# A change to a kernel

A Trainium2 kernel in raw Bass for eight cores. Each change is traced through the code before it is run; then its result is given, and at the end why.

## The inputs

From the reference program:

~~~python
kernel_name = 'mk_seq_postln_d1_jaxref_4096_993f40'
def setup_inputs(seed: int = 0):
    np.random.seed(seed)
    _w = jnp.asarray
    def _L0_attn_setup():
        import jax, jax.numpy as jnp
        import numpy as np
        import math
        HIDDEN = 4096
        N_HEADS = 32
        N_KV_HEADS = 8
        HEAD_DIM = HIDDEN // N_HEADS
        GROUPS = N_HEADS // N_KV_HEADS
        ROPE_THETA = 10000.0
        TOKEN_BUDGET = 128
        INIT_BUDGET = 128
        RECENT_BUDGET = 128
        CHUNK = 16
        B, S = (1, 2048)
        def _rotate_half(x):
            x1, x2 = jnp.split(x, 2, axis=-1)
            return jnp.concatenate([-x2, x1], axis=-1)
        def _rope(seq_len, dtype):
            inv_freq = 1.0 / ROPE_THETA ** (jnp.arange(0, HEAD_DIM, 2, dtype=jnp.float32) / HEAD_DIM)
            freqs = jnp.arange(seq_len, dtype=jnp.float32)[:, None] * inv_freq[None, :]
            emb = jnp.concatenate([freqs, freqs], axis=-1)
            return (jnp.cos(emb).astype(dtype), jnp.sin(emb).astype(dtype))
        key = jax.random.key(seed)
        ks = jax.random.split(key, 5)
        sc = 0.02
        return {'hidden_states': jax.random.normal(ks[0], (B, S, HIDDEN), dtype=jnp.float32), 'wq': jax.random.normal(ks[1], (N_HEADS * HEAD_DIM, HIDDEN), dtype=jnp.float32) * sc, 'wk': jax.random.normal(ks[2], (N_KV_HEADS * HEAD_DIM, HIDDEN), dtype=jnp.float32) * sc, 'wv': jax.random.normal(ks[3], (N_KV_HEADS * HEAD_DIM, HIDDEN), dtype=jnp.float32) * sc, 'wo': jax.random.normal(ks[4], (HIDDEN, N_HEADS * HEAD_DIM), dtype=jnp.float32) * sc}
    _L0_attn_in = _L0_attn_setup()
    def _L0_ffn_setup():
        import jax, jax.numpy as jnp
        import numpy as np
        BATCH, SEQ, D = (2, 2048, 4096)
        K, TOPK, RANK = (64, 16, 16)
        ALPHA = 32.0
        SCALING = ALPHA / RANK
        key = jax.random.key(seed)
        k1, k2, k3, k4 = jax.random.split(key, 4)
        x = jax.random.normal(k1, (BATCH, SEQ, D), dtype=jnp.float32)
        A = jax.random.normal(k2, (K, RANK, D), dtype=jnp.float32) * 0.02
        B = jax.random.normal(k3, (K, D, RANK), dtype=jnp.float32) * 0.02
        Wr = jax.random.normal(k4, (K, D), dtype=jnp.float32) * 0.02
        return {'x': x, 'A': A, 'B': B, 'Wr': Wr}
    _L0_ffn_in = _L0_ffn_setup()
    _d = {
        "L0_attn_hidden_states": _L0_attn_in["hidden_states"],
        "L0_attn_wq": _L0_attn_in["wq"],
        "L0_attn_wk": _L0_attn_in["wk"],
        "L0_attn_wv": _L0_attn_in["wv"],
        "L0_attn_wo": _L0_attn_in["wo"],
        "L0_ffn_A": _L0_ffn_in["A"],
        "L0_ffn_B": _L0_ffn_in["B"],
        "L0_ffn_Wr": _L0_ffn_in["Wr"],
    }
    _x0 = _d["L0_attn_hidden_states"]
    _d["L0_attn_hidden_states"] = jax.random.normal(jax.random.fold_in(jax.random.key(seed), 1), (4, 2048, 4096), dtype=_x0.dtype)
    del _x0
    return _d
~~~

## The kernel

This version passes the check below. Parts that the changes do not touch are left out, as marked.

~~~python
import numpy as np
import contextlib
import concourse.bass as bass
import concourse.mybir as mybir
from concourse.bass_utils import run_bass_kernel_spmd
F32 = mybir.dt.float32
BF16 = mybir.dt.bfloat16
AF = mybir.ActivationFunctionType
ALU = mybir.AluOpType
AX = mybir.AxisListType
NEG = -1e30
D = 4096
HD = 128
NH = 32
NKV = 8
S = 2048
NUNIT = 8
OWN = 1024
SCALE = 1.0 / float(np.sqrt(HD))
ORDER = [7, 0, 6, 1, 5, 2, 4, 3]
NSTEP = NH * NUNIT
def _unit(n):
    return ORDER[n % NUNIT]
def _halves(i):
    return [min(1024, 256 * (i + 1) - 1024 * a) for a in range(1 if i < 4 else 2)]
def _mids(i):
    if i == 0:
        return []
    return [(0, 2 * i)] if i <= 4 else [(0, 8), (8, 2 * i - 8)]
def _sums(counts):
    return [0] + np.cumsum(counts).tolist()
HALF = _sums([len(_halves(_unit(n))) for n in range(NSTEP)])
MULT = _sums([len(_mids(_unit(n))) for n in range(NSTEP)])
MASKED = _sums([1 if _unit(n) else 0 for n in range(NSTEP)])
def _items(q):
    return [("K", 0)] + [("Q", 0)] * (q % 2) + [("K", 1)] + [("V", x) for x in range(4)]
ITEMS = [(q, kind, x) for q in range(4) for kind, x in _items(q)]
NFIRST = len(ITEMS)
FIRST_ROPES = [item for item in ITEMS if item[1] != "V"]
FIRST_BANK = {("K", 0): 0, ("K", 1): 1, ("Q", 0): 2, ("V", 0): 4, ("V", 1): 5, ("V", 2): 6, ("V", 3): 7}
def _jobs():
    jobs = []
    for g in range(NKV):
        if g > 1:
            jobs += [("K", g, q, 6 * g) for q in range(4)]
        if g > 0:
            jobs += [("V", g, q, 6 * g + 1) for q in range(4)]
        for x in range(4):
            if g or x:
                jobs += [("Q", 4 * g + x, hf, 6 * g + 2 + x) for hf in range(2)]
    return jobs
JOBS = _jobs()
ROPES = [len(FIRST_ROPES) + k for k in _sums([1 if kind != "V" else 0 for kind, g, x, b in JOBS])]
VALS = _sums([1 if kind == "V" else 0 for kind, g, x, b in JOBS])
NBLOCK = 48
RING = [b for b in range(4, NBLOCK) if b != 6]
BLOCK_END = {b: j for j, (kind, g, x, b) in enumerate(JOBS)}
Q_READY = {g: ROPES[j + 1] for j, (kind, g, x, b) in enumerate(JOBS) if kind == "Q" and x == 1}
Q_READY[0] = len(FIRST_ROPES)
PER_HEAD = [4, 3, 3, 3] + [4] * (NH - 4)
def _count(kind):
    return 128 if kind == "V" else 32
FEED_SHARE = {7: 5.0, 0: 1.7, 6: 4.2, 1: 2.5, 5: 3.8, 2: 2.9, 4: 3.4, 3: 3.3}
def _plan():
# ... lines 65 to 69 left out
    for n in range(NSTEP + 3):
        row = [0, 0]
        if n < NSTEP:
            jobs_here = PER_HEAD[n // NUNIT]
            for p in range(2):
# ... lines 75 to 83 left out
                if j == len(JOBS) and not tail and ends[j - 1] < (n, p):
                    rots[j - 1] = (n, p)
                    row[p] += 1
                    tail = True
        feed.append(row)
    return feed, ends, rots
FEED, JOB_END, ROT_AT = _plan()
LAST_JOB = JOB_END[len(JOBS) - 1][0]
NSPILL = 28
PART_FROM = 241
def _part_plan():
# ... lines 95 to 98 left out
    for n in slots:
        for p in range(2):
            target += FEED_SHARE[_unit(n)] / total / 2
            upto = min(NUNIT * NSPILL, int(round(target * NUNIT * NSPILL)))
            for k in range(done, upto):
                if k % NSPILL == NSPILL - 1:
                    ends[k // NSPILL] = (n, p)
            feed[n][p] = upto - done
            done = upto
    return feed, ends
PART_FEED, PART_END = _part_plan()
def _jobs_at(table, n, p, kinds):
    return [j for j in range(len(JOBS)) if table[j] == (n, p) and JOBS[j][0] in kinds]
def _transposes():
    order = [("x", u, g) for u in (0, 1) for g in range(4)]
    for u in range(NUNIT):
        order += [("x", u + 2, g) for g in range(4) if u + 2 < NUNIT]
        if u:
            order.append(("h", u - 1, 0))
    order.append(("h", NUNIT - 1, 0))
    return {key: k for k, key in enumerate(order)}
TT = _transposes()
class Tensors:
    pass
def _drams(nc):
    t = Tensors()
    din = lambda n, sh, dt=F32: nc.dram_tensor(n, sh, dt, kind="ExternalInput").ap()
    t.xo = din("xo", [OWN, D])
    t.xk = din("xk", [4, 128, 32 * 512])
    t.wall = din("wall", [NBLOCK, 128, 32 * 128])
    t.wop = din("wop", [32, 128, 8 * 512])
    t.ap = din("ap", [8, 128, 4 * 1024])
    t.wrp = din("wrp", [128, 32 * 64])
    t.bp = din("bp", [8, 128, D])
    t.cosp = din("cosp", [HD, S])
    t.sinp = din("sinp", [HD, S])
    t.cneg0 = din("cneg0", [128, 128], BF16)
    t.cneg = din("cneg", [128, 128], BF16)
    t.tri = din("tri", [128, 128], BF16)
    t.initm = din("initm", [128, 128], BF16)
    t.ident = din("ident", [128, 128], BF16)
    t.rotPT = din("rotPT", [128, 128], BF16)
    t.y = nc.dram_tensor("y", [OWN, D], F32, kind="ExternalOutput").ap()
    t.oscr = nc.dram_tensor("oscr", [128, NUNIT, NH, 128], BF16, kind="Internal").ap()
    t.x1scr = nc.dram_tensor("x1scr", [OWN, D], F32, kind="Internal").ap()
    t.abscr = nc.dram_tensor("abscr", [16, 128, D], BF16, kind="Internal").ap()
    return t
def _allocate(nc, t):
    keep = contextlib.ExitStack()
    sb = lambda n, sh, dt: keep.enter_context(nc.sbuf_tensor(n, sh, dt))
    t.identb = sb("identb", [128, 128], BF16)
    with contextlib.ExitStack() as s:
        sb = lambda n, sh, dt: s.enter_context(nc.sbuf_tensor(n, sh, dt))
# ... lines 152 to 154 left out
        with contextlib.ExitStack() as a:
            a.enter_context(nc.sbuf_tensor("V0skip", [128, 16, 130], BF16))
            t.wq1b = a.enter_context(nc.sbuf_tensor("wq1b", [128, 16 * 128], BF16))
        t.V = [sb(f"V{j}", [128, 16, 130], BF16) for j in range(2)]
        t.Q = [sb(f"Q{j}", [128, OWN], BF16) for j in range(2)]
        with contextlib.ExitStack() as a:
            t.wq1a = a.enter_context(nc.sbuf_tensor("wq1a", [128, 16 * 128], BF16))
# ... lines 162 to 164 left out
        with contextlib.ExitStack() as a:
            t.wq0 = a.enter_context(nc.sbuf_tensor("wq0", [128, 32 * 128], BF16))
            t.wk1 = a.enter_context(nc.sbuf_tensor("wk1", [128, 32 * 128], BF16))
# ... lines 168 to 184 left out
    with contextlib.ExitStack() as s:
        t.pS = [s.enter_context(nc.psum_tensor(f"pS{j}", [128, 1024], F32)) for j in range(2)]
        t.pp = [s.enter_context(nc.psum_tensor(f"pp{j}", [128, 512], F32)) for j in range(2)]
        t.po = [s.enter_context(nc.psum_tensor(f"po{j}", [128, 512], F32)) for j in range(2)]
    with contextlib.ExitStack() as s:
        t.ps = [s.enter_context(nc.psum_tensor(f"ps{j}", [128, 512], F32)) for j in range(8)]
    with contextlib.ExitStack() as s:
        sb = lambda n, sh, dt: s.enter_context(nc.sbuf_tensor(n, sh, dt))
        with contextlib.ExitStack() as a:
            t.OTr = a.enter_context(nc.sbuf_tensor("OTr", [128, NUNIT, NH, 128], BF16))
        with contextlib.ExitStack() as a:
            t.A = [a.enter_context(nc.sbuf_tensor(f"A{j}", [128, 4 * 1024], BF16)) for j in range(8)]
        t.Y = [sb(f"Y{j}", [128, D], F32) for j in range(4)]
        with contextlib.ExitStack() as a:
            t.wo = [a.enter_context(nc.sbuf_tensor(f"wo{j}", [128, 8 * 512], BF16)) for j in range(4)]
        t.B = [sb(f"B{j}", [128, D], BF16) for j in range(4)]
        with contextlib.ExitStack() as a:
            t.part = [a.enter_context(nc.sbuf_tensor(f"part{j}", [128, 512], F32)) for j in range(NUNIT)]
        t.xz = [sb(f"xz{j}", [128, D], F32) for j in range(2)]
        t.z = [sb(f"z{j}", [128, D], BF16) for j in range(NUNIT)]
        t.hgT = [sb(f"hgT{j}", [128, 1024], BF16) for j in range(4)]
        t.wr = sb("wr", [128, 32 * 64], BF16)
        t.bns = sb("bns", [128, 8, 6], F32)
        t.mv = [sb(f"mv{j}", [128, 2], F32) for j in range(2)]
        t.sd = [sb(f"sd{j}", [128, 1], F32) for j in range(2)]
        t.eps = sb("eps", [128, 1], F32)
        t.rstd = [sb(f"rstd{j}", [128, 1], F32) for j in range(2)]
        t.nmr = [sb(f"nmr{j}", [128, 1], F32) for j in range(2)]
        t.R = sb("R", [128, 64], F32)
        t.rep = sb("rep", [128, 64], F32)
        t.t8a = sb("t8a", [128, 8], F32)
        t.t8b = sb("t8b", [128, 8], F32)
        t.ngmr = sb("ngmr", [128, 1], F32)
        t.ee = sb("ee", [128, 64], F32)
        t.g0 = sb("g0", [128, 64], F32)
        t.zg = sb("zg", [128, 1], F32)
        t.rzg = sb("rzg", [128, 1], F32)
        t.G = sb("G", [128, 64], F32)
    t.hg = [t.z[u][:, 0:1024] for u in range(NUNIT)]
    t.hT = [t.hgT[u][:] if u < 4 else t.z[u][:, 1024:2048] for u in range(NUNIT)]
    t.Bp = t.B + t.z[0:4]
    t.yb = [t.Y[u % 4] if u < 6 else t.xz[u % 2] for u in range(NUNIT)]
    with contextlib.ExitStack() as s:
        t.pb = [s.enter_context(nc.psum_tensor(f"pb{j}", [128, 512], F32)) for j in range(8)]
    with contextlib.ExitStack() as s:
        t.ptt = [s.enter_context(nc.psum_tensor(f"ptt{j}", [128, 1024], BF16)) for j in range(2)]
        with contextlib.ExitStack() as a:
            for j in range(2):
                a.enter_context(nc.psum_tensor(f"pskip{j}", [128, 512], F32))
            t.ph = [a.enter_context(nc.psum_tensor(f"ph{j}", [128, 1024], F32)) for j in range(2)]
    keep.close()
SEMS = (
    ["const", "bar", "ones", "cast"]
    + [f"w_in{j}{a}" for j in range(5) for a in "ab"] + [f"xk_in{j}" for j in range(32)] + ["st_mm", "v0_ev"]
    + ["p_mm", "kb_ok", "rot_mm", "m1_ok", "m2_ok", "rope_ok", "v_ev"]
    + ["s_mm", "cm_ok", "t8_ok", "ngm_ok", "m01_ok", "wm_ok", "exp_ok", "p_ok",
       "wn_ok", "n_ok", "pt_in0", "pt_in1", "av_mm", "rz_ok", "o_ev", "ot_tr", "o_out"]
    + [f"ot_in{u}" for u in range(NUNIT)] + ["wp_mm", "wp_ev", "xz_in0", "xz_in1", "wr_in"] + [f"wo_in{j}" for j in range(4)]
    + ["wo_mm", "pc_mm", "w7_mm", "zd_ok", "za_ok"]
    + ["res_ok", "bn_ok", "mv_ok", "eps_ok", "sd_ok", "rstd_ok", "nmr_ok", "x1b_ok", "x1f_ok", "x1_out", "tt_mm", "tt_ev"]
    + [f"a_in{j}" for j in range(8)] + [f"b_in{j}" for j in range(8)] + ["r_mm", "a_mm"]
    + ["rcp_ok", "ga_ok", "gn_ok", "gr_ok", "gb_ok", "ge_ok", "g0_ok", "gz_ok", "g_ok", "hg_ok"]
    + ["b_mm", "zz_ok", "y_ok"] + [f"y_in{j}" for j in range(6)] + [f"y_out{j}" for j in range(4)]
)
CONST_DMAS = 8
def _arrive(eng, s, stage):
    eng.nop().then_inc(s["bar"], 1)
    eng.wait_ge(s["bar"], 5 * stage)
def pe_rotate(te, t, s, r, bank):
    te.wait_ge(s["kb_ok"], r + 1)
    te.matmul(bank[:], t.rotb[:], t.kb[:], start=True, stop=True).then_inc(s["rot_mm"], 1)
def _own(t, x, ch):
    return t.X[:, 2 * x:2 * x + 2, ch, :].rearrange("p a (b c) -> p a b c", c=256)[:, :, :, 128:256]
def pe_start(te, t, s):
    for q in range(4):
        for k in range(8):
            te.wait_ge(s[f"xk_in{8 * q + k}"], 16)
            for kind, x in _items(q):
# ... lines 263 to 283 left out
                if k == 7:
                    ins.then_inc(s["st_mm"], 1)
        for r, item in enumerate(FIRST_ROPES):
            if item[0] == q:
                pe_rotate(te, t, s, r, t.ps[FIRST_BANK[item[1:]]])
def pe_projection(te, t, s):
    for j, (kind, g, x, blk) in enumerate(JOBS):
        bank = t.pp[j % 2]
        place = RING.index(blk) if blk != 3 else 0
# ... lines 293 to 339 left out
def pe_scores(te, t, s, n):
# ... lines 341 to 343 left out
    if n % NUNIT == 0:
        te.wait_ge(s["rope_ok"], Q_READY[h])
    for a, width in enumerate(_halves(i)):
        k = HALF[n] + a
        ps = t.pS[k % 2]
# ... lines 349 to 361 left out
def pe_output(te, t, s, n):
    i, h = _unit(n), n // NUNIT
    te.wait_ge(s[f"pt_in{n % 2}"], 16 * (n // 2 + 1))
    if n % 32 == 0 and n > 0:
        te.wait_ge(s["v_ev"], 4 * (h // 4))
        te.wait_ge(s["ones"], 2)
    if n > 1:
        te.wait_ge(s["o_ev"], n - 1)
    for kt in range(2 * (i + 1)):
        ins = te.matmul(t.po[n % 2][:, 0:129], t.PT[n % 2][:, kt, :],
                        t.V[(h // 4) % 2][:, kt, 0:129], start=(kt == 0), stop=(kt == 2 * i + 1))
    ins.then_inc(s["av_mm"], 1)
def pe_program(te, t, s):
# ... lines 375 to 411 left out
    for u in range(NUNIT):
        te.wait_ge(s["zd_ok" if u % 2 == 0 else "za_ok"], (28 if u % 2 == 0 else 20) + u // 2 + 1)
        for hh in range(NH):
# ... lines 415 to 418 left out
            if hh % 8 == 7 and u in (5, 7):
                if hh == 31:
                    ins.then_inc(s["w7_mm"], 1)
                pe_x1t(te, t, s, (u - 5) // 2, hh // 8)
            elif hh == 31:
                ins.then_inc(s["w7_mm"], 1)
    te.wait_ge(s["wr_in"], 16)
    for u in range(NUNIT):
# ... lines 427 to 431 left out
        for ch in range(32):
            if ch % 8 == 0:
                te.wait_ge(s["tt_ev"], TT["x", u, ch // 8] + 1)
            if u == 0 and ch % 4 == 0:
                te.wait_ge(s[f"a_in{ch // 4}"], 16)
            xt = t.z[u][:, ch * 128:(ch + 1) * 128]
            ar = t.A[ch // 4][:, (ch % 4) * 1024:(ch % 4 + 1) * 1024]
            ins = te.matmul(t.pb[2 + u % 2][:, 0:64], xt, t.wr[:, ch * 64:(ch + 1) * 64],
                            start=(ch == 0), stop=(ch == 31))
            if ch == 31:
                ins.then_inc(s["r_mm"], 1)
            for hf in range(2):
                ins = te.matmul(t.ph[u % 2][:, hf * 512:(hf + 1) * 512], xt, ar[:, hf * 512:(hf + 1) * 512],
                                start=(ch == 0), stop=(ch == 31))
            if ch == 31:
                ins.then_inc(s["a_mm"], 1)
            if ch % 8 == 7 and u + 2 < NUNIT:
                pe_x1t(te, t, s, u + 2, ch // 8)
        if u:
            pe_ht(te, t, s, u - 1)
    for u in range(NUNIT):
        te.wait_ge(s["tt_ev"], TT["h", u, 0] + 1)
        for dt in range(8):
            k = 8 * u + dt
            if k < 2:
                te.wait_ge(s["rcp_ok"], 7 + k)
            elif k < 6:
                te.wait_ge(s["hg_ok"], 7 + (k - 2) // 2)
            else:
                te.wait_ge(s["zz_ok"], k - 5)
            for kr in range(8):
                if k == 0:
                    te.wait_ge(s[f"b_in{kr}"], 16)
                ins = te.matmul(t.pb[2 + k % 6][:], t.hT[u][:, kr * 128:(kr + 1) * 128],
                                t.Bp[kr][:, dt * 512:(dt + 1) * 512], start=(kr == 0), stop=(kr == 7))
            ins.then_inc(s["b_mm"], 1)
            if k == 3:
                pe_ht(te, t, s, NUNIT - 1)
    _arrive(te, s, 2)
def pe_bank(te, t, s, use):
    if use < 2:
        te.wait_ge(s["za_ok"], 24 + use + 1)
    else:
        te.wait_ge(s["tt_ev"], use - 1)
    return t.ptt[use % 2]
def pe_x1t(te, t, s, u, g):
    te.wait_ge(s["x1b_ok"], u + 1)
    bank = pe_bank(te, t, s, TT["x", u, g])
    for k in range(8):
        ins = te.transpose(bank[:, k * 128:(k + 1) * 128], t.z[u][:, (8 * g + k) * 128:(8 * g + k + 1) * 128],
                           t.identb[:])
    ins.then_inc(s["tt_mm"], 1)
def pe_ht(te, t, s, u):
    te.wait_ge(s["hg_ok"], u + 1)
    bank = pe_bank(te, t, s, TT["h", u, 0])
    for k in range(8):
        ins = te.transpose(bank[:, k * 128:(k + 1) * 128], t.hg[u][:, k * 128:(k + 1) * 128], t.identb[:])
    ins.then_inc(s["tt_mm"], 1)
def _own_tokens(table, hf):
    return table[:].rearrange("p (b c) -> p b c", c=256)[:, 4 * hf:4 * hf + 4, 128:256]
def dve_rope(v, t, s, r, kind, g, x, bank, early):
    if kind == "K":
# ... lines 494 to 513 left out
def dve_choose(v, t, s, n):
    i = _unit(n)
    nch = 16 * (i + 1)
    for a, width in enumerate(_halves(i)):
        v.wait_ge(s["s_mm"], HALF[n] + a + 1)
        v.tensor_reduce(t.Cm[:, a * 64:a * 64 + width // 16],
# ... lines 520 to 532 left out
def dve_inverse(v, t, s, n):
    v.wait_ge(s["av_mm"], n + 1)
    if n > 1:
        v.wait_ge(s["o_ev"], n - 1)
    v.reciprocal(t.rz[n % 2][:], t.po[n % 2][:, 128:129]).then_inc(s["rz_ok"], 1)
def dve_mask(v, t, s, n):
    i = _unit(n)
    e = t.E[n % 2]
    v.wait_ge(s["m01_ok"], MASKED[n + 1])
    for kt0, nt in _mids(i):
        v.wait_ge(s["exp_ok"], HALF[n] + 1 if kt0 + nt <= 8 else HALF[n + 1])
        part = e[:, kt0 * 128:(kt0 + nt) * 128].rearrange("p (c k) -> p c k", k=16)
        v.tensor_tensor(part, part, t.M01[:, kt0 * 8:(kt0 + nt) * 8].to_broadcast([128, nt * 8, 16]),
                        ALU.mult).then_inc(s["p_ok"], 1)
def dve_program(v, t, s):
    v.memset(t.V[0][:, :, 128:129], 1.0).then_inc(s["ones"], 1)
    v.wait_ge(s["const"], 16 * CONST_DMAS)
    for r, (q, kind, x) in enumerate(FIRST_ROPES):
        dve_rope(v, t, s, r, kind, x if kind == "K" else 0, q if kind == "K" else q // 2,
                 t.ps[FIRST_BANK[kind, x]], True)
# ... lines 553 to 567 left out
    _arrive(v, s, 1)
    v.memset(t.eps[:], 1e-5).then_inc(s["eps_ok"], 1)
    for u in range(NUNIT):
        v.wait_ge(s["wo_mm"], u + 1)
        v.tensor_tensor(t.z[u][:, 0:512], t.pb[u][:], t.part[u][:], ALU.add).then_inc(s["zd_ok"], 1)
    for dt in range(1, 7):
        for u in range(0, NUNIT, 2):
            v.wait_ge(s["wo_mm"], 8 * dt + u + 1)
            v.tensor_copy(t.z[u][:, dt * 512:(dt + 1) * 512], t.pb[u][:]).then_inc(s["zd_ok"], 1)
    for u in range(4):
        dve_norm1(v, t, s, u)
    for u in range(NUNIT):
        dve_gates(v, t, s, u)
        if u + 4 < NUNIT:
            dve_norm1(v, t, s, u + 4)
    for u in range(NUNIT):
        dve_norm2(v, t, s, u)
    _arrive(v, s, 2)
def dve_stats(v, t, s, k):
    v.wait_ge(s["bn_ok"], 8 * (k + 1))
    v.bn_aggr(t.mv[k % 2][:], t.bns[:].rearrange("p a b -> p (a b)")).then_inc(s["mv_ok"], 1)
    v.wait_ge(s["sd_ok"], k + 1)
    v.reciprocal(t.rstd[k % 2][:], t.sd[k % 2][:]).then_inc(s["rstd_ok"], 1)
    v.wait_ge(s["rstd_ok"], k + 1)
    v.tensor_scalar(t.nmr[k % 2][:], t.mv[k % 2][:, 0:1], t.rstd[k % 2][:, 0:1], -1.0,
                    ALU.mult, ALU.mult).then_inc(s["nmr_ok"], 1)
def dve_norm1(v, t, s, u):
    xz = t.xz[u % 2]
    v.wait_ge(s["za_ok"], 24 + u + 1)
    v.wait_ge(s[f"xz_in{u % 2}"], 16 * (u // 2 + 1))
    v.tensor_tensor(xz[:], xz[:], t.z[u][:], ALU.add).then_inc(s["res_ok"], 1)
    v.wait_ge(s["res_ok"], u + 1)
    if u:
        v.wait_ge(s["mv_ok"], u)
    for c in range(8):
        v.bn_stats(t.bns[:, c, :], xz[:, c * 512:(c + 1) * 512]).then_inc(s["bn_ok"], 1)
    if u >= 2:
        v.wait_ge(s["x1f_ok"], u - 1)
    dve_stats(v, t, s, u)
def dve_gates(v, t, s, u):
    v.wait_ge(s["r_mm"], u + 1)
    v.tensor_copy(t.R[:], t.pb[2 + u % 2][:, 0:64]).then_inc(s["rcp_ok"], 1)
    v.wait_ge(s["rcp_ok"], u + 1)
    v.max(out=t.t8a[:], in_=t.R[:]).then_inc(s["ga_ok"], 1)
    v.wait_ge(s["ga_ok"], u + 1)
    v.tensor_scalar(t.ngmr[:], t.t8a[:, 0:1], -1.0, None, ALU.mult).then_inc(s["gn_ok"], 1)
    v.match_replace(out=t.rep[:], in_to_replace=t.t8a[:], in_values=t.R[:], imm_value=NEG).then_inc(s["gr_ok"], 1)
    v.wait_ge(s["gr_ok"], u + 1)
    v.max(out=t.t8b[:], in_=t.rep[:]).then_inc(s["gb_ok"], 1)
    v.wait_ge(s["gb_ok"], u + 1)
    v.wait_ge(s["ge_ok"], u + 1)
    v.scalar_tensor_tensor(t.g0[:], t.R[:], t.t8b[:, 7:8], t.ee[:], ALU.is_ge, ALU.mult,
                           accum_out=t.zg[:, 0:1]).then_inc(s["g0_ok"], 1)
    v.wait_ge(s["g0_ok"], u + 1)
    v.reciprocal(t.rzg[:], t.zg[:]).then_inc(s["gz_ok"], 1)
    v.wait_ge(s["gz_ok"], u + 1)
    v.tensor_scalar(t.G[:], t.g0[:], t.rzg[:, 0:1], 2.0, ALU.mult, ALU.mult).then_inc(s["g_ok"], 1)
    v.wait_ge(s["g_ok"], u + 1)
    v.wait_ge(s["a_mm"], u + 1)
    v.tensor_tensor(t.hg[u].rearrange("p (k r) -> p k r", r=16),
                    t.ph[u % 2][:].rearrange("p (k r) -> p k r", r=16),
                    t.G[:].to_broadcast([128, 64, 16]), ALU.mult).then_inc(s["hg_ok"], 1)
def dve_norm2(v, t, s, u):
    y = t.yb[u]
    if u < 6:
        v.wait_ge(s[f"y_in{u}"], 16)
    else:
        v.wait_ge(s["x1f_ok"], u + 1)
    v.wait_ge(s["mv_ok"], NUNIT + u)
    for dt in range(8):
        k = 8 * u + dt
        part = y[:, dt * 512:(dt + 1) * 512]
        v.wait_ge(s["b_mm"], k + 1)
        v.tensor_tensor(part, t.pb[2 + k % 6][:], part, ALU.add).then_inc(s["zz_ok"], 1)
        v.wait_ge(s["zz_ok"], k + 1)
        v.bn_stats(t.bns[:, dt, :], part).then_inc(s["bn_ok"], 1)
    if u < 2:
        v.wait_ge(s["x1f_ok"], 7 + u)
    else:
        v.wait_ge(s["y_ok"], u - 1)
    dve_stats(v, t, s, NUNIT + u)
def act_projected(sc, t, s, j):
    kind, g, x, blk = JOBS[j]
    sc.wait_ge(s["p_mm"], j + 1)
    if kind == "V":
        if g >= 2 and x == 0:
            sc.wait_ge(s["av_mm"], 32 * (g - 1))
        sc.copy(t.V[g % 2][:, 4 * x:4 * x + 4, 0:128],
                t.pp[j % 2][:].rearrange("p (b c) -> p b c", c=128)).then_inc(s["v_ev"], 1)
    else:
        act_half(sc, t, s, ROPES[j], t.pp[j % 2])
def act_half(sc, t, s, r, bank):
    if r:
        sc.wait_ge(s["rot_mm"], r)
        sc.wait_ge(s["m1_ok"], r)
    sc.copy(t.kb[:], bank[:]).then_inc(s["kb_ok"], 1)
def act_partial(sc, t, s, u):
    sc.wait_ge(s["wp_mm"], u + 1)
    sc.copy(t.part[u][:], t.pp[(len(JOBS) + u) % 2][:]).then_inc(s["wp_ev"], 1)
def act_exp(sc, t, s, n):
    i = _unit(n)
    sc.wait_ge(s["ngm_ok"], n + 1)
    if n >= 2:
        sc.wait_ge(s[f"pt_in{n % 2}"], 16 * (n // 2))
    for a, width in enumerate(_halves(i)):
        sc.activation(t.E[n % 2][:, a * 1024:a * 1024 + width], t.pS[(HALF[n] + a) % 2][:, 0:width], AF.Exp,
                      bias=t.ngm[n % 2][:, 0:1], scale=SCALE).then_inc(s["exp_ok"], 1)
def act_output(sc, t, s, n):
    i, hh = _unit(n), n // NUNIT
    sc.wait_ge(s["rz_ok"], n + 1)
    if n % 8 == 0 and hh:
        sc.wait_ge(s["ot_tr"], 16 * hh)
    sc.activation(t.Osb[:, i * 128:(i + 1) * 128], t.po[n % 2][:, 0:128], AF.Copy,
                  scale=t.rz[n % 2][:, 0:1]).then_inc(s["o_ev"], 1)
def act_program(sc, t, s):
    for k, (q, kind, x) in enumerate(ITEMS):
        sc.wait_ge(s["st_mm"], k + 1)
        if kind == "V":
# ... lines 686 to 692 left out
            act_partial(sc, t, s, u)
        if n < NSTEP:
            act_exp(sc, t, s, n)
        for j in _jobs_at(JOB_END, n, 1, "KVQ"):
            act_projected(sc, t, s, j)
        for u in [u for u in range(NUNIT) if PART_END[u] == (n, 1)]:
            act_partial(sc, t, s, u)
        if 2 <= n < NSTEP + 2:
            act_output(sc, t, s, n - 2)
    sc.wait_ge(s["o_ev"], NSTEP)
    _arrive(sc, s, 1)
    for dt in range(1, 7):
        for u in range(1, NUNIT, 2):
            sc.wait_ge(s["wo_mm"], 8 * dt + u + 1)
            sc.copy(t.z[u][:, dt * 512:(dt + 1) * 512], t.pb[u][:]).then_inc(s["za_ok"], 1)
    sc.wait_ge(s["eps_ok"], 1)
    for u in range(3):
        act_last(sc, t, s, u)
    act_norm_b(sc, t, s, 0)
    act_norm_f(sc, t, s, 0)
    act_last(sc, t, s, 3)
    act_norm_b(sc, t, s, 1)
    act_norm_f(sc, t, s, 1)
    act_last(sc, t, s, 4)
    for g in range(4):
        act_x1t(sc, t, s, 0, g)
    act_last(sc, t, s, 5)
    act_last(sc, t, s, 6)
    act_norm_b(sc, t, s, 2)
    act_norm_f(sc, t, s, 2)
    for g in range(4):
        act_x1t(sc, t, s, 1, g)
    act_last(sc, t, s, 7)
    for u in range(NUNIT):
        for g in range(4):
            if u + 2 < NUNIT:
                act_x1t(sc, t, s, u + 2, g)
            if g == 1 and u + 3 < NUNIT:
                act_norm_b(sc, t, s, u + 3)
            if g == 2 and u + 3 < NUNIT:
                act_norm_f(sc, t, s, u + 3)
        if u:
            act_ht(sc, t, s, u - 1)
        sc.wait_ge(s["gn_ok"], u + 1)
        if u:
            sc.wait_ge(s["g0_ok"], u)
        sc.activation(t.ee[:], t.R[:], AF.Exp, bias=t.ngmr[:, 0:1]).then_inc(s["ge_ok"], 1)
    act_ht(sc, t, s, NUNIT - 1)
    for u in range(NUNIT):
        k = NUNIT + u
        act_sd(sc, t, s, k)
        sc.wait_ge(s["nmr_ok"], k + 1)
        sc.activation(t.yb[u][:], t.yb[u][:], AF.Identity, bias=t.nmr[k % 2][:, 0:1],
                      scale=t.rstd[k % 2][:, 0:1]).then_inc(s["y_ok"], 1)
    _arrive(sc, s, 2)
def act_last(sc, t, s, u):
    sc.wait_ge(s["w7_mm"], u + 1)
    sc.copy(t.z[u][:, 7 * 512:8 * 512], t.pb[u][:]).then_inc(s["za_ok"], 1)
def act_sd(sc, t, s, k):
    sc.wait_ge(s["mv_ok"], k + 1)
    sc.activation(t.sd[k % 2][:], t.mv[k % 2][:, 1:2], AF.Sqrt, bias=t.eps[:, 0:1]).then_inc(s["sd_ok"], 1)
def act_norm_b(sc, t, s, u):
    act_sd(sc, t, s, u)
    sc.wait_ge(s["nmr_ok"], u + 1)
    sc.activation(t.z[u][:], t.xz[u % 2][:], AF.Identity, bias=t.nmr[u % 2][:, 0:1],
                  scale=t.rstd[u % 2][:, 0:1]).then_inc(s["x1b_ok"], 1)
def act_norm_f(sc, t, s, u):
    sc.wait_ge(s["x1b_ok"], u + 1)
    sc.activation(t.xz[u % 2][:], t.xz[u % 2][:], AF.Identity, bias=t.nmr[u % 2][:, 0:1],
                  scale=t.rstd[u % 2][:, 0:1]).then_inc(s["x1f_ok"], 1)
def act_x1t(sc, t, s, u, g):
    use = TT["x", u, g]
    sc.wait_ge(s["tt_mm"], use + 1)
    sc.copy(t.z[u][:, g * 1024:(g + 1) * 1024], t.ptt[use % 2][:]).then_inc(s["tt_ev"], 1)
def act_ht(sc, t, s, u):
    use = TT["h", u, 0]
    sc.wait_ge(s["tt_mm"], use + 1)
    sc.copy(t.hT[u], t.ptt[use % 2][:]).then_inc(s["tt_ev"], 1)
def pool_half(gp, t, s, blk, dst, sem, a):
    gp.dma_start(out=dst, in_=t.wall[blk, :, a * 2048:(a + 1) * 2048]).then_inc(s[f"w_in{sem}" + "ab"[a]], 16)
def pool_quarter(gp, t, s, place, a):
    blk = RING[place]
    if place >= 2:
        gp.wait_ge(s["p_mm"], BLOCK_END[RING[place - 2]] + 1)
    else:
        gp.wait_ge(s["st_mm"], NFIRST)
    gp.dma_start(out=t.wb[place % 2][:, a * 1024:(a + 1) * 1024],
                 in_=t.wall[blk, :, a * 1024:(a + 1) * 1024]).then_inc(s[f"w_in{place % 2}" + "ab"[a // 2]], 16)
def pool_x(gp, t, s, tq, ks):
    for k in ks:
        gp.dma_start(out=t.X[:, tq, 4 * k:4 * k + 4, :],
                     in_=t.xk[tq, :, 2048 * k:2048 * (k + 1)]).then_inc(s[f"xk_in{8 * tq + k}"], 16)
# ... lines 785 to 797 left out
def pool_m1(gp, t, s, j):
    kind, g, x, blk = JOBS[j]
    r = ROPES[j]
    gp.wait_ge(s["kb_ok"], r + 1)
    if r:
        gp.wait_ge(s["rope_ok"], r)
    if kind == "K":
        gp.tensor_tensor(t.m1[:], t.kb[:], t.cosb[:, x * 512:(x + 1) * 512], ALU.mult).then_inc(s["m1_ok"], 1)
    else:
        shape = lambda a: a[:].rearrange("p (b c) -> p b c", c=128)
        gp.tensor_tensor(shape(t.m1), shape(t.kb), _own_tokens(t.cosb, x), ALU.mult).then_inc(s["m1_ok"], 1)
def pool_program(gp, t, s):
# ... lines 810 to 823 left out
    for n in range(NSTEP + 3):
# ... lines 825 to 831 left out
        if n >= 8 and n % 3 == 2 and (n - 8) // 3 < 64:
            k, c = (n - 8) // 12, (n - 8) // 3 % 4
            src = t.ap[k] if k < 8 else t.bp[k - 8]
            gp.dma_start(out=t.abscr[k, 32 * c:32 * c + 32], in_=src[32 * c:32 * c + 32]).then_inc(s["cast"], 16)
        if n < NSTEP and _unit(n):
            pool_near(gp, t, s, n)
# ... lines 838 to 849 left out
def pool_wo(gp, t, s, k):
    gp.dma_start(out=t.wo[k % 4][:], in_=t.wop[k]).then_inc(s[f"wo_in{k % 4}"], 16)
def sp_program(sp, t, s):
    for dst, src in ((t.identb, t.ident), (t.rotb, t.rotPT), (t.cosb, t.cosp), (t.sinb, t.sinp),
                     (t.cneg0b, t.cneg0), (t.cnegb, t.cneg), (t.trib, t.tri), (t.initb, t.initm)):
        sp.dma_start(out=dst[:], in_=src).then_inc(s["const"], 16)
# ... lines 856 to 861 left out
            hh = n // 8 - 1
            sp.wait_ge(s["ot_tr"], 16 * (hh + 1))
            sp.dma_start(out=t.oscr[:, :, hh, :], in_=t.OT[:]).then_inc(s["o_out"], 16)
        if n == LAST_JOB + 1:
            sp.wait_ge(s["o_out"], 16 * NSPILL)
            sp.wait_ge(s["p_mm"], len(JOBS))
        if LAST_JOB < n <= LAST_JOB + NUNIT:
            u = n - LAST_JOB - 1
            sp.dma_start(out=t.OTr[:, u, 0:NSPILL, :], in_=t.oscr[:, u, 0:NSPILL, :]).then_inc(s[f"ot_in{u}"], 16)
    sp.wait_ge(s["ot_tr"], 16 * NH)
    _arrive(sp, s, 1)
    for u in (1, 0):
        if u == 0:
            sp.wait_ge(s["zd_ok"], 8)
        sp.dma_start(out=t.xz[u][:], in_=t.xo[u * 128:(u + 1) * 128, :]).then_inc(s[f"xz_in{u}"], 16)
    sp.wait_ge(s["cast"], 16 * 64)
    for u in range(NUNIT):
        sp.wait_ge(s["w7_mm"], u + 1)
        sp.dma_start(out=t.A[u][:], in_=t.abscr[u]).then_inc(s[f"a_in{u}"], 16)
        if u == 2:
            sp_x1(sp, t, s, 0)
        if u == 4:
            sp_x1(sp, t, s, 1)
        if u == 7:
            sp_x1(sp, t, s, 2)
    for k in range(4):
        sp.dma_start(out=t.Bp[k][:], in_=t.abscr[8 + k]).then_inc(s[f"b_in{k}"], 16)
    for u in range(3, 6):
        sp_x1(sp, t, s, u)
        if u > 3:
            sp_b(sp, t, s, u)
    sp_b(sp, t, s, 6)
    sp_b(sp, t, s, 7)
    sp.wait_ge(s["a_mm"], NUNIT)
    for u in range(4):
        sp_resid(sp, t, s, u)
    for u in range(NUNIT):
        sp.wait_ge(s["y_ok"], u + 1)
        sp.dma_start(out=t.y[u * 128:(u + 1) * 128, :], in_=t.yb[u][:]).then_inc(s[f"y_out{u % 4}"], 16)
        if u < 2:
            sp.wait_ge(s[f"y_out{u}"], 16)
            sp_resid(sp, t, s, u + 4)
    for r in range(4):
        sp.wait_ge(s[f"y_out{r}"], 32)
    _arrive(sp, s, 2)
def sp_weights(sp, t, s, n):
    i = _unit(n)
    if i == 0:
        sp.wait_ge(s["exp_ok"], HALF[n + 1])
    else:
        sp.wait_ge(s["n_ok"], MASKED[n + 1])
        sp.wait_ge(s["p_ok"], MULT[n + 1])
    if n >= 2:
        sp.wait_ge(s["av_mm"], n - 1)
    sp.dma_start_transpose(out=t.PT[n % 2][:, 0:2 * (i + 1), :],
                           in_=t.E[n % 2][:, 0:256 * (i + 1)]).then_inc(s[f"pt_in{n % 2}"], 16)
def sp_head(sp, t, s, hh):
    sp.wait_ge(s["o_ev"], 8 * (hh + 1))
    if hh >= NSPILL:
        sp.wait_ge(s["p_mm"], len(JOBS))
        sp.dma_start_transpose(out=t.OTr[:, :, hh, :], in_=t.Osb[:]).then_inc(s["ot_tr"], 16)
    else:
        if hh:
            sp.wait_ge(s["o_out"], 16 * hh)
        sp.dma_start_transpose(out=t.OT[:], in_=t.Osb[:]).then_inc(s["ot_tr"], 16)
def sp_x1(sp, t, s, u):
    sp.wait_ge(s["x1f_ok"], u + 1)
    sp.dma_start(out=t.x1scr[u * 128:(u + 1) * 128, :], in_=t.xz[u % 2][:]).then_inc(s["x1_out"], 16)
    sp.wait_ge(s["x1_out"], 16 * (u + 1))
    sp.dma_start(out=t.xz[u % 2][:], in_=t.xo[(u + 2) * 128:(u + 3) * 128, :]).then_inc(s[f"xz_in{u % 2}"], 16)
def sp_b(sp, t, s, k):
    sp.wait_ge(s["tt_mm"], TT["h", k - 4, 0] + 1)
    sp.dma_start(out=t.Bp[k][:], in_=t.abscr[8 + k]).then_inc(s[f"b_in{k}"], 16)
def sp_resid(sp, t, s, u):
    sp.dma_start(out=t.yb[u][:], in_=t.x1scr[u * 128:(u + 1) * 128, :]).then_inc(s[f"y_in{u}"], 16)
def build(nc):
    t = _drams(nc)
    _allocate(nc, t)
    with contextlib.ExitStack() as es:
        s = {name: es.enter_context(nc.semaphore(name)) for name in SEMS}
        with nc.Block() as block:
            block.tensor(lambda te: pe_program(te, t, s))
            block.vector(lambda v: dve_program(v, t, s))
            block.scalar(lambda sc: act_program(sc, t, s))
            block.gpsimd(lambda gp: pool_program(gp, t, s))
            block.sync(lambda sp: sp_program(sp, t, s))
def _weight_blocks(wq, wk, wv):
    blocks = []
    for g in range(NKV):
        blocks += [wk[g * 128:(g + 1) * 128], wv[g * 128:(g + 1) * 128]]
        blocks += [wq[(4 * g + x) * 128:(4 * g + x + 1) * 128] for x in range(4)]
    a = np.stack(blocks).reshape(NBLOCK, 128, 32, 128)
    return np.ascontiguousarray(a.transpose(0, 3, 2, 1)).reshape(NBLOCK, 128, 32 * 128)
def host_inputs(inputs):
    import ml_dtypes
# ... lines 957 to 979 left out
    for c in range(8):
# ... lines 981 to 991 left out
        initm[:, (8 if par == 0 else 0):(16 if par == 0 else 8)] = 1.0
        in_maps.append({
            "xo": np.ascontiguousarray(xb[rows]), "xk": xk, "wall": wall, "wop": wop,
            "ap": ap, "wrp": wrp, "bp": bp,
            "cosp": np.ascontiguousarray(cos_t[pos].T),
# ... lines 997 to 1001 left out
        })
        metas.append((b, rows))
    return in_maps, metas
_CACHE = {}
def get_nc():
    if "nc" not in _CACHE:
        nc = bass.Bass("TRN2", target_bir_lowering=False)
        build(nc)
        _CACHE["nc"] = nc
    return _CACHE["nc"]
def kernel(**inputs):
    nc = get_nc()
    in_maps, metas = host_inputs(inputs)
    res = run_bass_kernel_spmd(nc, in_maps, core_ids=list(range(8)))
    out = np.zeros((4, S, D), np.float32)
    for c in range(8):
        b, rows = metas[c]
        out[b, rows] = np.asarray(res.results[c]["y"], dtype=np.float32)
    return out
~~~

## The check

Each version is built for the chip and then run in the instruction-level simulator with its race detector on. The run must end, and the outputs must be finite and agree with the reference within bounds. A version can fail by a data race, a semaphore race, a deadlock, NaN or inf, wrong values, a read of memory that it has not written, or a refusal by the build. The simulator fills memory that was never written with NaN and refuses most reads of bytes that still belong to an earlier tile.

## Change 1, to the kernel above

~~~diff
--- before.py
+++ after.py
@@ -112,12 +112,15 @@
 def _transposes():
     order = [("x", u, g) for u in (0, 1) for g in range(4)]
     for u in range(NUNIT):
-        order += [("x", u + 2, g) for g in range(4) if u + 2 < NUNIT]
-        if u:
-            order.append(("h", u - 1, 0))
+        for g in range(4):
+            if g == 3 and u:
+                order.append(("h", u - 1, 0))
+            if u + 2 < NUNIT:
+                order.append(("x", u + 2, g))
     order.append(("h", NUNIT - 1, 0))
     return {key: k for k, key in enumerate(order)}
 TT = _transposes()
+LAST = [6, 7, 0, 1, 2, 3, 4, 5]
 class Tensors:
     pass
 def _drams(nc):
@@ -208,8 +211,8 @@
         t.mv = [sb(f"mv{j}", [128, 2], F32) for j in range(2)]
         t.sd = [sb(f"sd{j}", [128, 1], F32) for j in range(2)]
         t.eps = sb("eps", [128, 1], F32)
-        t.rstd = [sb(f"rstd{j}", [128, 1], F32) for j in range(2)]
-        t.nmr = [sb(f"nmr{j}", [128, 1], F32) for j in range(2)]
+        t.rstd = [sb(f"rstd{j}", [128, 1], F32) for j in range(NUNIT + 2)]
+        t.nmr = [sb(f"nmr{j}", [128, 1], F32) for j in range(NUNIT + 2)]
         t.R = sb("R", [128, 64], F32)
         t.rep = sb("rep", [128, 64], F32)
         t.t8a = sb("t8a", [128, 8], F32)
@@ -223,7 +226,7 @@
     t.hg = [t.z[u][:, 0:1024] for u in range(NUNIT)]
     t.hT = [t.hgT[u][:] if u < 4 else t.z[u][:, 1024:2048] for u in range(NUNIT)]
     t.Bp = t.B + t.z[0:4]
-    t.yb = [t.Y[u % 4] if u < 6 else t.xz[u % 2] for u in range(NUNIT)]
+    t.yb = t.Y + t.xz + t.xz
     with contextlib.ExitStack() as s:
         t.pb = [s.enter_context(nc.psum_tensor(f"pb{j}", [128, 512], F32)) for j in range(8)]
     with contextlib.ExitStack() as s:
@@ -445,14 +448,14 @@
                                 start=(ch == 0), stop=(ch == 31))
             if ch == 31:
                 ins.then_inc(s["a_mm"], 1)
+            if ch == 31 and u:
+                pe_ht(te, t, s, u - 1)
             if ch % 8 == 7 and u + 2 < NUNIT:
                 pe_x1t(te, t, s, u + 2, ch // 8)
-        if u:
-            pe_ht(te, t, s, u - 1)
-    for u in range(NUNIT):
+    for p, u in enumerate(LAST):
         te.wait_ge(s["tt_ev"], TT["h", u, 0] + 1)
         for dt in range(8):
-            k = 8 * u + dt
+            k = 8 * p + dt
             if k < 2:
                 te.wait_ge(s["rcp_ok"], 7 + k)
             elif k < 6:
@@ -583,13 +586,20 @@
     for u in range(NUNIT):
         dve_norm2(v, t, s, u)
     _arrive(v, s, 2)
+def _slot(k):
+    return k if k < NUNIT else NUNIT + k % 2
 def dve_stats(v, t, s, k):
     v.wait_ge(s["bn_ok"], 8 * (k + 1))
+    if k >= 2:
+        v.wait_ge(s["nmr_ok"], k - 1)
+        v.wait_ge(s["sd_ok"], k - 1)
     v.bn_aggr(t.mv[k % 2][:], t.bns[:].rearrange("p a b -> p (a b)")).then_inc(s["mv_ok"], 1)
     v.wait_ge(s["sd_ok"], k + 1)
-    v.reciprocal(t.rstd[k % 2][:], t.sd[k % 2][:]).then_inc(s["rstd_ok"], 1)
+    if k >= NUNIT + 2:
+        v.wait_ge(s["y_ok"], k - NUNIT - 1)
+    v.reciprocal(t.rstd[_slot(k)][:], t.sd[k % 2][:]).then_inc(s["rstd_ok"], 1)
     v.wait_ge(s["rstd_ok"], k + 1)
-    v.tensor_scalar(t.nmr[k % 2][:], t.mv[k % 2][:, 0:1], t.rstd[k % 2][:, 0:1], -1.0,
+    v.tensor_scalar(t.nmr[_slot(k)][:], t.mv[k % 2][:, 0:1], t.rstd[_slot(k)][:, 0:1], -1.0,
                     ALU.mult, ALU.mult).then_inc(s["nmr_ok"], 1)
 def dve_norm1(v, t, s, u):
     xz = t.xz[u % 2]
@@ -601,8 +611,6 @@
         v.wait_ge(s["mv_ok"], u)
     for c in range(8):
         v.bn_stats(t.bns[:, c, :], xz[:, c * 512:(c + 1) * 512]).then_inc(s["bn_ok"], 1)
-    if u >= 2:
-        v.wait_ge(s["x1f_ok"], u - 1)
     dve_stats(v, t, s, u)
 def dve_gates(v, t, s, u):
     v.wait_ge(s["r_mm"], u + 1)
@@ -627,25 +635,18 @@
     v.tensor_tensor(t.hg[u].rearrange("p (k r) -> p k r", r=16),
                     t.ph[u % 2][:].rearrange("p (k r) -> p k r", r=16),
                     t.G[:].to_broadcast([128, 64, 16]), ALU.mult).then_inc(s["hg_ok"], 1)
-def dve_norm2(v, t, s, u):
-    y = t.yb[u]
-    if u < 6:
-        v.wait_ge(s[f"y_in{u}"], 16)
-    else:
-        v.wait_ge(s["x1f_ok"], u + 1)
-    v.wait_ge(s["mv_ok"], NUNIT + u)
+def dve_norm2(v, t, s, p):
+    y = t.yb[LAST[p]]
+    v.wait_ge(s["x1f_ok"], p + 1)
+    v.wait_ge(s["mv_ok"], NUNIT + p)
     for dt in range(8):
-        k = 8 * u + dt
+        k = 8 * p + dt
         part = y[:, dt * 512:(dt + 1) * 512]
         v.wait_ge(s["b_mm"], k + 1)
         v.tensor_tensor(part, t.pb[2 + k % 6][:], part, ALU.add).then_inc(s["zz_ok"], 1)
         v.wait_ge(s["zz_ok"], k + 1)
         v.bn_stats(t.bns[:, dt, :], part).then_inc(s["bn_ok"], 1)
-    if u < 2:
-        v.wait_ge(s["x1f_ok"], 7 + u)
-    else:
-        v.wait_ge(s["y_ok"], u - 1)
-    dve_stats(v, t, s, NUNIT + u)
+    dve_stats(v, t, s, NUNIT + p)
 def act_projected(sc, t, s, j):
     kind, g, x, blk = JOBS[j]
     sc.wait_ge(s["p_mm"], j + 1)
@@ -706,60 +707,67 @@
             sc.wait_ge(s["wo_mm"], 8 * dt + u + 1)
             sc.copy(t.z[u][:, dt * 512:(dt + 1) * 512], t.pb[u][:]).then_inc(s["za_ok"], 1)
     sc.wait_ge(s["eps_ok"], 1)
-    for u in range(3):
-        act_last(sc, t, s, u)
+    act_last(sc, t, s, 0)
+    act_last(sc, t, s, 1)
     act_norm_b(sc, t, s, 0)
-    act_norm_f(sc, t, s, 0)
+    act_last(sc, t, s, 2)
+    act_norm_b(sc, t, s, 1)
     act_last(sc, t, s, 3)
-    act_norm_b(sc, t, s, 1)
-    act_norm_f(sc, t, s, 1)
     act_last(sc, t, s, 4)
     for g in range(4):
         act_x1t(sc, t, s, 0, g)
     act_last(sc, t, s, 5)
+    act_norm_b(sc, t, s, 2)
     act_last(sc, t, s, 6)
-    act_norm_b(sc, t, s, 2)
-    act_norm_f(sc, t, s, 2)
     for g in range(4):
         act_x1t(sc, t, s, 1, g)
     act_last(sc, t, s, 7)
     for u in range(NUNIT):
         for g in range(4):
+            if g == 3 and u:
+                act_ht(sc, t, s, u - 1)
             if u + 2 < NUNIT:
                 act_x1t(sc, t, s, u + 2, g)
             if g == 1 and u + 3 < NUNIT:
                 act_norm_b(sc, t, s, u + 3)
-            if g == 2 and u + 3 < NUNIT:
-                act_norm_f(sc, t, s, u + 3)
-        if u:
-            act_ht(sc, t, s, u - 1)
+        if u >= 3 and u + 3 > NUNIT:
+            act_norm_f(sc, t, s, u - 6)
         sc.wait_ge(s["gn_ok"], u + 1)
         if u:
             sc.wait_ge(s["g0_ok"], u)
         sc.activation(t.ee[:], t.R[:], AF.Exp, bias=t.ngmr[:, 0:1]).then_inc(s["ge_ok"], 1)
     act_ht(sc, t, s, NUNIT - 1)
-    for u in range(NUNIT):
-        k = NUNIT + u
+    for p in range(NUNIT):
+        k = NUNIT + p
+        y = t.yb[LAST[p]]
+        if p + 2 < NUNIT:
+            act_norm_f(sc, t, s, p + 2)
         act_sd(sc, t, s, k)
         sc.wait_ge(s["nmr_ok"], k + 1)
-        sc.activation(t.yb[u][:], t.yb[u][:], AF.Identity, bias=t.nmr[k % 2][:, 0:1],
-                      scale=t.rstd[k % 2][:, 0:1]).then_inc(s["y_ok"], 1)
+        sc.activation(y[:], y[:], AF.Identity, bias=t.nmr[_slot(k)][:, 0:1],
+                      scale=t.rstd[_slot(k)][:, 0:1]).then_inc(s["y_ok"], 1)
     _arrive(sc, s, 2)
 def act_last(sc, t, s, u):
     sc.wait_ge(s["w7_mm"], u + 1)
     sc.copy(t.z[u][:, 7 * 512:8 * 512], t.pb[u][:]).then_inc(s["za_ok"], 1)
 def act_sd(sc, t, s, k):
     sc.wait_ge(s["mv_ok"], k + 1)
+    if k >= 2:
+        sc.wait_ge(s["rstd_ok"], k - 1)
     sc.activation(t.sd[k % 2][:], t.mv[k % 2][:, 1:2], AF.Sqrt, bias=t.eps[:, 0:1]).then_inc(s["sd_ok"], 1)
 def act_norm_b(sc, t, s, u):
     act_sd(sc, t, s, u)
     sc.wait_ge(s["nmr_ok"], u + 1)
-    sc.activation(t.z[u][:], t.xz[u % 2][:], AF.Identity, bias=t.nmr[u % 2][:, 0:1],
-                  scale=t.rstd[u % 2][:, 0:1]).then_inc(s["x1b_ok"], 1)
-def act_norm_f(sc, t, s, u):
-    sc.wait_ge(s["x1b_ok"], u + 1)
-    sc.activation(t.xz[u % 2][:], t.xz[u % 2][:], AF.Identity, bias=t.nmr[u % 2][:, 0:1],
-                  scale=t.rstd[u % 2][:, 0:1]).then_inc(s["x1f_ok"], 1)
+    sc.activation(t.z[u][:], t.xz[u % 2][:], AF.Identity, bias=t.nmr[u][:, 0:1],
+                  scale=t.rstd[u][:, 0:1]).then_inc(s["x1b_ok"], 1)
+def act_norm_f(sc, t, s, p):
+    u = LAST[p]
+    if p < 2:
+        sc.wait_ge(s["x1b_ok"], u + 1)
+    else:
+        sc.wait_ge(s[f"y_in{u}"], 16)
+    sc.activation(t.yb[u][:], t.yb[u][:], AF.Identity, bias=t.nmr[u][:, 0:1],
+                  scale=t.rstd[u][:, 0:1]).then_inc(s["x1f_ok"], 1)
 def act_x1t(sc, t, s, u, g):
     use = TT["x", u, g]
     sc.wait_ge(s["tt_mm"], use + 1)
@@ -875,32 +883,41 @@
             sp.wait_ge(s["zd_ok"], 8)
         sp.dma_start(out=t.xz[u][:], in_=t.xo[u * 128:(u + 1) * 128, :]).then_inc(s[f"xz_in{u}"], 16)
     sp.wait_ge(s["cast"], 16 * 64)
-    for u in range(NUNIT):
-        sp.wait_ge(s["w7_mm"], u + 1)
-        sp.dma_start(out=t.A[u][:], in_=t.abscr[u]).then_inc(s[f"a_in{u}"], 16)
-        if u == 2:
-            sp_x1(sp, t, s, 0)
-        if u == 4:
-            sp_x1(sp, t, s, 1)
-        if u == 7:
-            sp_x1(sp, t, s, 2)
-    for k in range(4):
+    sp_a(sp, t, s, 0)
+    sp_out(sp, t, s, 0)
+    sp_a(sp, t, s, 1)
+    sp_out(sp, t, s, 1)
+    sp_a(sp, t, s, 2)
+    sp_in(sp, t, s, 2)
+    sp_a(sp, t, s, 3)
+    sp_in(sp, t, s, 3)
+    sp_a(sp, t, s, 4)
+    sp_out(sp, t, s, 2)
+    sp_a(sp, t, s, 5)
+    sp_in(sp, t, s, 4)
+    sp_out(sp, t, s, 3)
+    sp_a(sp, t, s, 6)
+    sp_in(sp, t, s, 5)
+    sp_a(sp, t, s, 7)
+    for k in range(2):
         sp.dma_start(out=t.Bp[k][:], in_=t.abscr[8 + k]).then_inc(s[f"b_in{k}"], 16)
-    for u in range(3, 6):
-        sp_x1(sp, t, s, u)
-        if u > 3:
-            sp_b(sp, t, s, u)
-    sp_b(sp, t, s, 6)
-    sp_b(sp, t, s, 7)
+    sp_out(sp, t, s, 4)
+    sp_in(sp, t, s, 6)
+    sp_out(sp, t, s, 5)
+    sp_in(sp, t, s, 7)
+    for k in range(2, 4):
+        sp.dma_start(out=t.Bp[k][:], in_=t.abscr[8 + k]).then_inc(s[f"b_in{k}"], 16)
+    for k in range(4, 8):
+        sp_b(sp, t, s, k)
     sp.wait_ge(s["a_mm"], NUNIT)
     for u in range(4):
         sp_resid(sp, t, s, u)
-    for u in range(NUNIT):
-        sp.wait_ge(s["y_ok"], u + 1)
-        sp.dma_start(out=t.y[u * 128:(u + 1) * 128, :], in_=t.yb[u][:]).then_inc(s[f"y_out{u % 4}"], 16)
-        if u < 2:
-            sp.wait_ge(s[f"y_out{u}"], 16)
-            sp_resid(sp, t, s, u + 4)
+    for p, u in enumerate(LAST):
+        sp.wait_ge(s["y_ok"], p + 1)
+        sp.dma_start(out=t.y[u * 128:(u + 1) * 128, :], in_=t.yb[u][:]).then_inc(s[f"y_out{p % 4}"], 16)
+        if p < 2:
+            sp.wait_ge(s[f"y_out{p}"], 16)
+            sp_resid(sp, t, s, p + 4)
     for r in range(4):
         sp.wait_ge(s[f"y_out{r}"], 32)
     _arrive(sp, s, 2)
@@ -924,11 +941,16 @@
         if hh:
             sp.wait_ge(s["o_out"], 16 * hh)
         sp.dma_start_transpose(out=t.OT[:], in_=t.Osb[:]).then_inc(s["ot_tr"], 16)
-def sp_x1(sp, t, s, u):
-    sp.wait_ge(s["x1f_ok"], u + 1)
+def sp_a(sp, t, s, u):
+    sp.wait_ge(s["w7_mm"], u + 1)
+    sp.dma_start(out=t.A[u][:], in_=t.abscr[u]).then_inc(s[f"a_in{u}"], 16)
+def sp_out(sp, t, s, u):
+    sp.wait_ge(s["res_ok"], u + 1)
     sp.dma_start(out=t.x1scr[u * 128:(u + 1) * 128, :], in_=t.xz[u % 2][:]).then_inc(s["x1_out"], 16)
-    sp.wait_ge(s["x1_out"], 16 * (u + 1))
-    sp.dma_start(out=t.xz[u % 2][:], in_=t.xo[(u + 2) * 128:(u + 3) * 128, :]).then_inc(s[f"xz_in{u % 2}"], 16)
+def sp_in(sp, t, s, u):
+    sp.wait_ge(s["x1_out"], 16 * (u - 1))
+    sp.wait_ge(s["x1b_ok"], u - 1)
+    sp.dma_start(out=t.xz[u % 2][:], in_=t.xo[u * 128:(u + 1) * 128, :]).then_inc(s[f"xz_in{u % 2}"], 16)
 def sp_b(sp, t, s, k):
     sp.wait_ge(s["tt_mm"], TT["h", k - 4, 0] + 1)
     sp.dma_start(out=t.Bp[k][:], in_=t.abscr[8 + k]).then_inc(s[f"b_in{k}"], 16)
~~~

### Trace

1. The diff, in order.
- `_transposes`: ("h", u-1) moves before x group 3 of unit u+2; `LAST` is added.
- `rstd`, `nmr`: 2 → 10 tiles of [128,1] each.
- `yb`: now Y0..Y3, xz0, xz1, xz0, xz1.
- PE: `pe_ht` moves to ch 31 before `pe_x1t`; the last phase walks `LAST`.
- DVE: `_slot`; new waits in `dve_stats`; `dve_norm1` loses its x1f_ok wait; `dve_norm2` walks `LAST`.
- ACT: `act_last`, `act_norm_b`, `act_x1t` and `act_ht` are reordered; `act_norm_f` is deferred and works on `yb`; `act_sd` gains a wait.
- SP: `sp_x1` becomes `sp_out` (res_ok, x1_out) and `sp_in` (x1_out, x1b_ok, xz_in); `sp_a` is added, and A/B loads and output order change.

2. Transpose numbering. For u=1 the table gives x(3,0), x(3,1), x(3,2), h0, x(3,3). PE issues x at ch 7, 15 and 23, then at ch 31 `pe_ht(0)` and x(3,3). ACT at g == 3 runs `act_ht(u-1)` before `act_x1t(u+2,3)`. For u=0 there is no h; for u=6 and 7 only h. All three agree, so bank parity and the tt_mm/tt_ev counts hold.

3. Slots. k=0..7 own slots 0..7; k=8, 10, 12, 14 use slot 8 and the odd ones slot 9. At k=10 the reciprocal waits `y_ok` 1, the increment of p=0, the reader of slot 8. At k=15 it waits y_ok 6, p=5, k=13, slot 9. mv[k%2] is rewritten after nmr_ok k-1 and sd_ok k-1, which cover both earlier readers. sd[k%2] is rewritten after rstd_ok k-1. Unit statistics 0..7 therefore survive until the late `act_norm_f`. The growth is 16 tiny tiles.

4. Could ACT, PE, DVE and SP cycle? `act_norm_b(0)` follows act_last(1); DVE's stats(0) needs sd_ok 1 from it, and za_ok 25 is already given. PE at u=5 needs x1b_ok 1, which depends only on earlier w7_mm. For the middle: `sp_in(5)` waits x1b_ok 4, and `sp_a(7)` follows it. `act_norm_b(3)` stands in ACT's loop u=0 after x1t(2,1), which PE issues at ch 15 of u=0; a_in7 is first needed at ch 28. No cycle there. `sp_in(4)` needs x1b_ok 3, given after act_last(5); PE has not yet needed a_in6. norm1(4) waits for norm_b(4) at ACT u=1, after x1t(3,1), which needs only x1b_ok 4. norm1(7), after gates(3), pairs with norm_b(7) at ACT u=4. No cycle appears in the printed lines; the waits at the start of PE's unit loop are left out.

5. Last phase. p=0 uses u=6, whose residual sits in xz0; `act_norm_f(0)` waits x1b_ok 7 and normalises xz0 in place. p=1 does the same with xz1. For p=2..5, Y0..Y3 are filled by `sp_resid` after a_mm 8, and norm_f waits `y_in{u}`. For p=6, yb[4] is xz0: SP waits y_out0 16 before `sp_resid(4)`, and norm_f waits y_in4. DVE waits x1f_ok p+1, counted in the same order. PE takes hT[6] after its tt_ev; at k=3 it issues `pe_ht(7)`, and p=1 waits for it. Banks pb[2..7] keep the rcp_ok and hg_ok waits, all of which concern units 6 and 7. This closes.

6. x1scr now holds the unnormalised sum. The writers are sp_out(0..5) after res_ok; the readers are sp_resid(0..5). Before these reads SP passes `sp_in(7)`, with x1_out 16·6 = 96, the total of all six stores. The values match, since norm_f applies rstd[u] and nmr[u] afterwards.

7. Does every partial wait on x1_out name one store? The old `sp_x1` stored, then waited 16(u+1) at once, so only one store was in flight. Now SP issues:
- `sp_out(0)`: x1scr unit 0 from xz0, +16;
- `sp_a(1)`, which waits only on w7_mm 2;
- `sp_out(1)`: x1scr unit 1 from xz1, +16, after res_ok 2;
- `sp_a(2)`;
- `sp_in(2)`: `sp.wait_ge(s["x1_out"], 16 * (u - 1))`, i.e. 16, then a load into xz0.

Is store 0 complete before store 1 is issued? res_ok 2 comes from dve_norm1(1), which waits za_ok 26 and xz_in1 16; neither depends on x1_out. No earlier wait on x1_out exists. So two stores share the semaphore when the wait for 16 begins.

8. Could queue order close it? The Trainium skill's DMA page says completion is not FIFO per issuing engine, and that two DMAs in flight on one semaphore can fill each other's count. A mixture of the two stores' increments can meet the wait while store 0 is still reading xz0. The x1b_ok 1 wait covers ACT's read of xz0, not the DMA's. By this wait alone, the load of unit 2 into xz0 is then unordered with store 0's read.

9. The other x1_out waits: in3 wants 32 with only stores 0 and 1 issued, a full total. Then out2, in4 wants 48; out3, in5 wants 64; out4, in6 wants 80; out5, in7 wants 96. Each is the total issued so far. Only `sp_in(2)` is ambiguous. By contrast xz_in is split by parity, with the next load behind x1b_ok, and y_out{p%4} waits 16 before its second store or takes the full 32.

10. Ranking. The one fault found is the wait of 16 on x1_out with two independent stores in flight. It exists in program structure on every schedule. The ambiguous wait is what is supposed to order store 0's read of xz0 and the load into xz0. Space, deadlock and values show no fault in the printed lines. The forecast is a semaphore race at `sp_in(2)`; what remains for a pass is that the checker might treat same-queue stores as completing in order.

Verdict before the run: it fails with a semaphore race (chance of passing: 10 in 100).

### Result

The version failed with a semaphore race.

~~~text
SemaphoreRace: SP (I-27417) waits for semaphore $203 x1_out >= 16, which can be met by SP (I-27410) (incremented it to 16) and also by SP (I-27414) (incremented it to 32): on hardware the wait may pass after either.
~~~

## Trying a fix

Steps 7 to 9 found this fault: I-27410 is `sp_out(0)`'s store, I-27414 `sp_out(1)`'s, I-27417 `sp_in(2)`'s wait on x1_out. The repair must complete store 0 before store 1 is issued; `sp_out` can do this without another semaphore.

~~~diff
--- before.py
+++ after.py
@@ -947,4 +947,6 @@
 def sp_out(sp, t, s, u):
     sp.wait_ge(s["res_ok"], u + 1)
+    if u:
+        sp.wait_ge(s["x1_out"], 16 * u)
     sp.dma_start(out=t.x1scr[u * 128:(u + 1) * 128, :], in_=t.xz[u % 2][:]).then_inc(s["x1_out"], 16)
 def sp_in(sp, t, s, u):
~~~

Each store now starts after all earlier ones have landed, so 16, 32 and later totals each name a fixed set of stores, and `sp_in(2)` also orders store 0's read of xz0 before its load. The added wait depends only on stores already issued, so it closes no cycle. Space, semaphore count and arithmetic stay unchanged. The remaining risk is a fault that the first message hid, perhaps against a left-out wait in PE's unit loop. Chance of passing: 91 in 100.

The patched version passed the check.

The run confirms that the reported race is gone and that no second fault shows in the simulator; the patched version was not run on a chip. The new wait adds more order than needed: store 1 reads another buffer, yet now waits for store 0, so their overlap is given up. From unit 2 on it repeats a total already awaited. "must complete store 0 before store 1 is issued" is false: one semaphore per `xz` buffer, with targets `16 * (u // 2)`, would also do.

## Why change 1 failed

The deciding rule is in the Trainium skill's DMA page: completion is not FIFO per issuing engine, and two DMAs in flight on one semaphore can fill each other's count. The earlier kernel was safe because `sp_x1` waited for `16 * (u + 1)` straight after each store. A chip could be harmed (not run): DMA engines that have finished both stores can fill the count of 16 while another engine is still at store 0. Unit 2's load may then overwrite `xz0` while store 0 still reads it, spoiling `x1scr`, if the two DMAs move the same bytes on different engines; within one ring the load's write comes after the store's read.

The trace in hindsight. Step 7 decided it; steps 8 and 9 hold as well, with the "unordered" of step 8 taken of this wait alone: within one ring the load's write comes after the store's read.

Step 4 is false in two places, neither touching the verdict. "depends only on earlier w7_mm": `x1b_ok` 1 also needs `xz_in0` 16 and DVE's first statistics. "needs only x1b_ok 4": x(3,1) is use 13, so `pe_bank` also waits `tt_ev` 12, and PE must reach ch 15 of unit 1.

Step 4's finding of no cycle rests partly on the left-out start of PE's unit loop. The patched version, which keeps that ordering and adds one effective wait on SP, ran to the end, so no deadlock occurs in the simulator.

To carry over. When a change splits a store-then-wait pair so that a second DMA can be issued before the wait, check that each wait equals the whole count issued so far on its semaphore; a smaller target may be met by the other DMA, unless the other was issued only after the first had landed.
